# A change to a kernel

A Trainium2 kernel in raw Bass. Each change is traced through the code before it is run; then its result is given, and at the end why.

## The inputs

From the reference program:

~~~python
kernel_name = 'mk_lm_tower_d1_tok_ids1024_r4_347945'
~~~

The reference program's inputs, by name, type and shape:

~~~text
x: int32 [64, 256]
L0_tok_embed_table: float32 [32768, 256]
L0_attn_Wf: float32 [256, 256]
L0_attn_Wi: float32 [256, 256]
L0_attn_Wh: float32 [256, 256]
L0_ffn_fast_b: float32 [16, 16]
L0_ffn_w_fc: float32 [1024, 256]
L0_ffn_w_proj: float32 [256, 1024]
L0_ffn_u: float32 [1024, 16]
L0_ffn_v: float32 [16, 256]
L0_ffn_gate: float32 []
~~~

## The kernel

This version passes the check below. Parts that the changes do not touch are left out, as marked.

~~~python
from contextlib import ExitStack
import concourse.bass as bass
from concourse import mybir
ALU = mybir.AluOpType
ACT = mybir.ActivationFunctionType
AX = mybir.AxisListType.X
F32 = mybir.dt.float32
F16 = mybir.dt.float16
BF16 = mybir.dt.bfloat16
I32 = mybir.dt.int32
P = 128
SEQS, T = 64, 256
D = 256
V = 32768
HID = 1024
R = 16
CHUNK = 512
N = SEQS * T // CHUNK
TILES = CHUNK // P
KD = D // P
FC = HID // P
# ... lines 22 to 27 left out
FIRST_LOOP, LAST_LOOP = 3, N - 4
def build(nc, ids, table, wf, wi, wh, fast_b, w_fc, w_proj, u, v, gate, out):
    ctx = ExitStack()
    with ctx:
        def sb(name, shape, dt=F32):
            return ctx.enter_context(nc.sbuf_tensor(name, shape, dt))
        def sem(name):
            return ctx.enter_context(nc.semaphore(name))
        ident = sb("ident", [P, P])
        w_hi = sb("w_hi", [P, KD, 6, P], F16)
        w_lo = sb("w_lo", [P, KD, 6, P], F16)
        w_back = sb("w_back", [P, 6])
        fc_t = sb("fc_t", [P, KD, HID], BF16)
# ... lines 41 to 46 left out
        idx_all = sb("idx_all", [P, N * TILES], I32)
# ... lines 48 to 51 left out
        h0 = sb("h0", [P, 2, TILES, D])
# ... lines 53 to 81 left out
        fc_a = sb("fc_a", [P, FC, D])
        fc_b = sb("fc_b", [P, FC, D])
        fc_s = sb("fc_s", [P, 3, FC])
        fc_inv = sb("fc_inv", [P, FC])
        pj_raw = sb("pj_raw", [P, KD, HID])
        pj_a = sb("pj_a", [P, KD, HID])
        pj_s = sb("pj_s", [P, 3, KD])
        pj_b = sb("pj_b", [P, KD, P])
        u_raw = sb("u_raw", [P, FC, R])
        u_0 = sb("u_0", [P, FC, R])
        u_1 = sb("u_1", [P, FC, R])
        u_hi = sb("u_hi", [P, FC, R], F16)
        u_parts = sb("u_parts", [P, FC, 2, 2, 2, R])
# ... lines 95 to 106 left out
        v_sb = sb("v_sb", [R, D])
        fb_sb = sb("fb_sb", [R, R])
        fb_t = sb("fb_t", [R, R])
        a_sb = sb("a_sb", [R, D])
        a_sq = sb("a_sq", [R, D])
        a_ss = sb("a_ss", [R, 1])
        a_norm = sb("a_norm", [R, 1])
        a_pow = sb("a_pow", [R, 1], I32)
        a_inv = sb("a_inv", [R, 1])
        a_nb = sb("a_nb", [R, P])
        plus_half = sb("plus_half", [R, 1])
        ones = sb("ones", [P, P])
        a_hi = sb("a_hi", [P, KD, R], F16)
        turned = ctx.enter_context(nc.psum_tensor("turned", [P, 1024], F32))
        y_ps = ctx.enter_context(nc.psum_tensor("y_ps", [P, TILES, D], F32))
        bank = [ctx.enter_context(nc.psum_tensor(f"bank{k}", [P, CHUNK], F32)) for k in range(4)]
        gate_bank = (0, 1, 2, 3, 1, 2)
# ... lines 124 to 137 stand in the diff
        fc_ready, fc_turned, fc_copied, pj_ready, pj_turned, pj_copied, pj_spread = (sem(x) for x in (
            "fc_ready", "fc_turned", "fc_copied", "pj_ready", "pj_turned", "pj_copied", "pj_spread"))
        pool_passed, dve_passed = sem("pool_passed"), sem("dve_passed")
        raw_cleared = sem("raw_cleared")
# ... lines 142 to 151 left out
        x_hi_ready = [sem("x_hi_ready0"), sem("x_hi_ready1")]
        x_lo_ready = [sem("x_lo_ready0"), sem("x_lo_ready1")]
# ... lines 154 to 172 left out
        def wait(eng, s, count):
            if not isinstance(count, int) or count > 0:
                eng.wait_ge(s, count)
        def pass_on(eng, passed, n):
            if not isinstance(n, int):
                eng.sem_inc(passed, 1)
        def steps(eng, step):
# ... lines 180 to 184 left out
            for n in range(LAST_LOOP + 1, N + 1):
                step(n, n // 2, n % 2)
        def known_below(n, limit):
            return not isinstance(n, int) or n < limit
        block = ctx.enter_context(nc.Block())
        @block.sync
        def _(sp):
# ... lines 192 to 194 left out
            sp.dma_start(v_sb[:, :], v[:, :]).then_inc(low_in, 16)
            sp.dma_start(fb_sb[:, :], fast_b[:, :]).then_inc(low_in, 16)
            sp.dma_start(gate_sb[:, :], gate.partition_broadcast(P)).then_inc(low_in, 16)
            sp.dma_start(u_raw[:, :, :], u.rearrange("(g p) r -> p g r", p=P)).then_inc(low_in, 16)
            sp.dma_start(fc_raw[:, :, :], w_fc.rearrange("(g p) d -> p g d", p=P)).then_inc(fc_in, 16)
            sp.dma_start(pj_raw[:, :, :], w_proj.rearrange("(g p) f -> p g f", p=P)).then_inc(pj_in, 16)
            def step(n, h, par):
                if isinstance(n, int) and n == 0:
                    return
                m, even = n - 1, 1 - par
                first = sp.snap(m * CHUNK) if not isinstance(m, int) else m * CHUNK
# ... lines 206 to 209 left out
            for s in stored:
                sp.wait_ge(s, 16 * (N // 2))
        @block.gpsimd
        def _(pool):
            pool.memset(ident[:, :], 0.0).then_inc(blank_ready, 1)
            pool.memset(minus_half[:, :], -0.5).then_inc(consts_ready, 1)
            pool.memset(plus_half[:, :], 0.5).then_inc(consts_ready, 1)
            pool.memset(ones[:, :], 1.0).then_inc(consts_ready, 1)
# ... lines 218 to 227 stand in the diff
                pass_on(pool, pool_passed, c)
                for j in range(TILES):
                    pool.indirect_dma_start(
                        rows_raw[:, par, j, :], None, table,
                        bass.IndirectOffsetOnAxis(ap=idx_now[:, par, j:j + 1], axis=0),
                        bounds_check=V - 1, oob_is_err=False).then_inc(gathered[par], 16)
            def root(k, c):
                pool.wait_ge(moments_ready[k], TILES * (c + 1))
                pass_on(pool, pool_passed, c)
                pool.tensor_scalar(var_eps[k][:, :], moments[k][:, :, 1], EPS, None, ALU.add)\
                    .then_inc(var_ready[k], 1)
# ... lines 239 to 256 stand in the diff
                        wait(pool, scanned, 4 * (n - 1) + 2 * e + 2)
# ... lines 258 to 278 stand in the diff
                    pool.wait_ge(y_scaled, m + 1)
                    pool.tensor_tensor(out_sb[:, 1 - par, :, :], y_sb[:, :, :], h1[:, 1 - par, :, :], ALU.add)\
                        .then_inc(out_ready, 1)
            steps(pool, step)
        @block.scalar
        def _(act):
            for b in range(3):
                act.wait_ge(w_turned, b + 1)
                act.activation(w_hi[:, :, :, :].rearrange("p k g e -> p (k g e)")[:, b * 512:(b + 1) * 512],
                               bank[b][:, :], ACT.Copy).then_inc(w_hi_ready, 1)
            act.wait_ge(fc_in, 16)
            for g in range(FC):
                act.activation(fc_a[:, g, :], fc_raw[:, g, :], ACT.Abs, accum_out=fc_s[:, 0, g:g + 1])\
                    .then_inc(abs_summed, 1)
            act.wait_ge(pj_in, 16)
            for k in range(KD):
                act.activation(pj_a[:, k, :], pj_raw[:, k, :], ACT.Abs, accum_out=pj_s[:, 0, k:k + 1])\
                    .then_inc(abs_summed, 1)
            def x_high(k, c):
                act.wait_ge(x_turned[k], c + 1)
                act.activation(x_hi[k][:, :, :], turned_cols, ACT.Copy).then_inc(x_hi_ready[k], 1)
            x_high(0, 0)
            def low_high(m):
                act.wait_ge(low_done, m + 1)
                wait(act, fc_done, FC * m)
                act.activation(low[:, :], bank[0][:, :], ACT.Copy).then_inc(low_hi_ready, 1)
# ... lines 305 to 311 stand in the diff
                    .then_inc(pj_copied, 1)
            def step(n, h, par):
                m = n - 1
                front = known_below(n, N)
                back = not isinstance(n, int) or n > 0
# ... lines 317 to 321 left out
                if front:
                    for e in range(KD):
                        for q, (dst, func, bias) in enumerate((
# ... lines 325 to 332 left out
                            if q >= 2:
                                wait(act, cand_ready, 2 * (n - 1) + e + 1)
                            act.activation(dst[:, e, :], bank[gate_bank[3 * e + g]][:, :], func, bias=bias,
# ... lines 336 to 348 stand in the diff
                            .then_inc(u_copied, 1)
                for p in range(FC // 2):
                    if back:
                        for f in (2 * p, 2 * p + 1):
                            act.wait_ge(fc_done, FC * m + f + 1)
                            wait(act, sq_ready, 4 * m + p - 1)
                            act.activation(relu[:, p % 2, f % 2, :], bank[fc_bank[f]][:, :], ACT.Relu,
# ... lines 356 to 358 left out
                        act.activation(sq[:, p % 2, :, :], relu[:, p % 2, :, :], ACT.Square)\
                            .then_inc(sq_ready, 1)
                    if p == 1 and known_below(n, N - 1):
                        act.wait_ge(gate_done, 6 * (n + 1))
                        x_high(0, n + 1)
                    if isinstance(n, int) and n == 1:
# ... lines 365 to 368 left out
        def _(pe):
            pe.wait_ge(ident_ready, 1)
            pe.wait_ge(ids_masked, 1)
            pe.transpose(y_ps[:, 0, 0:P], ids_f[:, 3, :], ident[:, :]).then_inc(ids_turned, 1)
            pe.wait_ge(w_scaled, 1)
            for b in range(3):
                for q in range(4):
# ... lines 376 to 390 stand in the diff
                    for j in range(TILES):
                        ins = pe.transpose(turned_cols[:, e, j * P:(j + 1) * P],
                                           normed[k][:, j, e * P:(e + 1) * P], ident[:, :])
                ins.then_inc(x_turned[k], 1)
            turn(0, 0)
            def turn_bound():
                pe.wait_ge(bound_set, 1)
                pe.transpose(y_ps[:, 2, P:D], bound_b[:, :], ident[:, :]).then_inc(bound_spread, 1)
            def spread_proj_scale():
                pe.wait_ge(scales_set, KD)
                for k in range(KD):
# ... lines 402 to 413 stand in the diff
                pe.wait_ge(fc_copied, 4)
                for b in range(2):
                    for q in range(4):
                        ins = pe.transpose(y_half[b][:, q * P:(q + 1) * P],
                                           u_parts[:, 4 * b + q, :, :, :, :].rearrange("p a b c r -> p (a b c r)"),
                                           ident[:, :])
                    ins.then_inc(u_turned, 1)
            def turn_proj(b):
                pe.wait_ge(pj_ready, KD)
# ... lines 423 to 426 left out
                for f in range(2):
                    for k in range(KD):
                        ins = pe.transpose(y_ps[:, 2 * (b % 2) + f, k * P:(k + 1) * P],
                                           pj_raw[:, k, (2 * b + f) * P:(2 * b + f + 1) * P], ident[:, :])
                ins.then_inc(pj_turned, 1)
# ... lines 432 to 437 stand in the diff
                    pe.wait_ge(relu_ready, FC * (n - 2) + 6)
                for k in range(KD):
                    pe.matmul(bank[0][:, :], low_a[:, k, :], x_hi[1][:, k, :], start=(k == 0), stop=False)
                    ins = pe.matmul(bank[0][:, :], low_a[:, k, :], x_lo[1][:, k, :], start=False, stop=(k == KD - 1))
                ins.then_inc(low_done, 1)
            def step(n, h, par):
                m = n - 1
                front = known_below(n, N)
                back = not isinstance(n, int) or n > 0
                if front:
                    pe.wait_ge(x_hi_ready[0], n + 1)
                    pe.wait_ge(x_lo_ready[0], n + 1)
                    for p in range(6):
                        e, g = divmod(p, 3)
                        if p < 4:
                            wait(pe, relu_ready, FC * (n - 2) + (6, 7, 8, 5)[p])
# ... lines 454 to 463 stand in the diff
                        for k in range(KD):
                            for w in (w_hi, w_lo):
                                for x in (x_hi, x_lo):
                                    ins = pe.matmul(bank[gate_bank[p]][:, :], w[:, k, q, :], x[0][:, k, :],
                                                    start=(k == 0 and w is w_hi and x is x_hi),
                                                    stop=(k == KD - 1 and w is w_lo and x is x_lo))
                        ins.then_inc(gate_done, 1)
                        if back and p == 1:
                            pe.wait_ge(h1_ready, n)
# ... lines 473 to 488 stand in the diff
                for f in range(FC):
                    if back:
                        if f == 1:
                            pe.wait_ge(low_ready, m + 1)
                            pe.wait_ge(low_hi_ready, m + 1)
                        elif f > 3:
                            pe.wait_ge(relu_ready, FC * m + f - 3)
                        elif front:
# ... lines 497 to 499 left out
                        dst = bank[fc_bank[f]]
                        for k in range(KD):
                            pe.matmul(dst[:, :], fc_t[:, k, f * P:(f + 1) * P], x_hi[1][:, k, :],
                                      start=(k == 0), stop=False)
                            pe.matmul(dst[:, :], fc_t[:, k, f * P:(f + 1) * P], x_lo[1][:, k, :],
                                      start=False, stop=False)
                        if f == 0:
# ... lines 507 to 513 stand in the diff
                    if isinstance(n, int) and n == 1 and f in (1, 2, 4, 5):
                        turn_proj((1, 2, 4, 5).index(f))
                if front:
                    pe.wait_ge(scanned, 4 * (n + 1))
                    ahead = min(n + 2, N) if isinstance(n, int) else n + 2
                    pe.wait_ge(x_hi_ready[0], ahead)
                    pe.wait_ge(x_lo_ready[0], ahead)
                    for j in range(TILES):
                        for e in range(KD):
                            ins = pe.transpose(turned_rows[:, j, e * P:(e + 1) * P],
                                               hid[:, e, j * P:(j + 1) * P], ident[:, :])
                    ins.then_inc(hid_turned, 1)
                if back:
                    wait(pe, y_scaled, m)
                    if isinstance(n, int) and n == 1:
                        pe.wait_ge(pj_copied, 4)
                    for f in range(FC):
# ... lines 531 to 533 left out
                        for j in range(TILES):
                            for part in (sq_hi, sq_lo):
                                ins = pe.matmul(y_ps[:, j, :], part[:, f, j * P:(j + 1) * P], proj_t[:, f, :],
                                                start=(f == 0 and j % 2 == 0 and part is sq_hi),
                                                stop=(f == FC - 1 and part is sq_lo), skip_group_check=True)
                    ins.then_inc(y_done, 1)
            steps(pe, step)
        @block.vector
        def _(dve):
            chain = [0]
            def mark(ins):
                chain[0] += 1
                return ins.then_inc(dve_chain, 1)
            def settle():
                dve.wait_ge(dve_chain, chain[0])
            dve.wait_ge(ids_in, 16)
            mark(dve.tensor_copy(ids_f[:, 0, :], ids_sb[:, :]))
            settle()
            mark(dve.tensor_scalar(ids_f[:, 1, :], ids_f[:, 0, :], 0.0, float(V), ALU.is_lt, ALU.mult))
            settle()
            mark(dve.tensor_tensor(ids_f[:, 0, :], ids_f[:, 0, :], ids_f[:, 1, :], ALU.add))
            settle()
            mark(dve.tensor_scalar(ids_f[:, 1, :], ids_f[:, 0, :], 0.0, None, ALU.is_ge))
            settle()
            mark(dve.scalar_tensor_tensor(ids_f[:, 2, :], ids_f[:, 0, :], float(V), ids_f[:, 1, :], ALU.is_lt, ALU.mult))
            settle()
            mark(dve.scalar_tensor_tensor(ids_f[:, 1, :], ids_f[:, 0, :], -float(V), ids_f[:, 2, :], ALU.add, ALU.mult))
            settle()
            dve.tensor_scalar(ids_f[:, 3, :], ids_f[:, 1, :], float(V), None, ALU.add).then_inc(ids_masked, 1)
            dve.wait_ge(ids_turned, 1)
            dve.tensor_copy(idx_all[:, :], y_ps[:, 0, 0:P]).then_inc(idx_ready, 1)
            dve.wait_ge(w_in, 48)
            mark(dve.tensor_reduce(w_max[:, :], w_raw[:, :, :], AX, ALU.max, apply_absolute_value=True))
            settle()
            mark(dve.tensor_scalar(w_max[:, :], w_max[:, :], 2.0 ** -60, None, ALU.max))
            settle()
            mark(dve.tensor_scalar(w_pow[:, :], w_max[:, :].bitcast(I32), EXPONENT, None, ALU.bitwise_and))
            settle()
            mark(dve.tensor_scalar(w_back[:, :], w_pow[:, :].bitcast(F32), 1 / W_TOP, None, ALU.mult))
            settle()
            mark(dve.reciprocal(w_inv[:, :], w_back[:, :]))
            settle()
            for g in range(6):
# ... lines 577 to 594 stand in the diff
                dve.tensor_scalar(rows_pos[:, :, :], rows_raw[:, par, :, :], 0.0, FMAX, ALU.max, ALU.min)\
                    .then_inc(raw_split, 1)
                dve.tensor_scalar(rows_neg[:, :, :], rows_raw[:, par, :, :], 0.0, -FMAX, ALU.min, ALU.max)\
                    .then_inc(raw_split, 1)
            def guard_sum(c, par):
                dve.wait_ge(raw_split, 2 * (c + 1))
                dve.tensor_tensor(h0[:, par, :, :], rows_pos[:, :, :], rows_neg[:, :, :], ALU.add).then_inc(h0_ready, 1)
# ... lines 602 to 608 left out
            def normalise(k, c, rows):
                dve.wait_ge(rstd_ready[k], c + 1)
                wait(dve, x_turned[k], c)
                for j in range(TILES):
                    dve.tensor_scalar(normed[k][:, j, :], rows[:, j, :], moments[k][:, j, 0:1],
                                      rstd[k][:, j:j + 1], ALU.subtract, ALU.mult).then_inc(normed_ready[k], 1)
            def x_low(k, c):
                dve.wait_ge(x_hi_ready[k], c + 1)
                dve.tensor_tensor(x_lo[k][:, :, :], turned_cols, x_hi[k][:, :, :], ALU.subtract)\
                    .then_inc(x_lo_ready[k], 1)
            def scale_low_rank():
                dve.wait_ge(a_rooted, 1)
                mark(dve.tensor_scalar(a_norm[:, :], a_norm[:, :], 2.0 ** -60, None, ALU.max))
                settle()
                mark(dve.tensor_scalar(a_pow[:, :], a_norm[:, :].bitcast(I32), EXPONENT, None, ALU.bitwise_and))
                settle()
# ... lines 625 to 635 stand in the diff
                for s in range(2):
                    for q in range(2):
                        mark(dve.tensor_copy(low_av[:, :, s, 0, q, :], a_hi[:, :, :]))
                        mark(dve.tensor_tensor(low_av[:, :, s, 1, q, :], a_cols, a_hi[:, :, :], ALU.subtract))
                settle()
                dve.tensor_copy(a_nb[:, 0:1], a_inv[:, :]).then_inc(low_a_ready, 1)
            def over_rank(column):
                return column.unsqueeze(2).to_broadcast([P, FC, R])
            def prepare_scales():
                dve.wait_ge(abs_summed, FC + KD)
                mark(dve.tensor_scalar(fc_s[:, 0, :], fc_s[:, 0, :], 1 / D, 1e-5, ALU.mult, ALU.max))
                mark(dve.tensor_scalar(pj_s[:, 0, :], pj_s[:, 0, :], 1 / HID, 1e-5, ALU.mult, ALU.max))
                dve.wait_ge(anorm_spread, 1)
                dve.wait_ge(low_in, 64)
                mark(dve.scalar_tensor_tensor(u_0[:, :, :], u_raw[:, :, :], gate_sb[:, :],
                                              y_ps[:, 2, 0:R].unsqueeze(1).to_broadcast([P, FC, R]),
                                              ALU.mult, ALU.mult))
                settle()
                for q, half in ((1, 0.5), (2, -0.5)):
                    mark(dve.tensor_scalar(fc_s[:, q, :], fc_s[:, 0, :], half, None, ALU.mult))
                    mark(dve.tensor_scalar(pj_s[:, q, :], pj_s[:, 0, :], half, None, ALU.mult))
                mark(dve.reciprocal(fc_inv[:, :], fc_s[:, 0, :]))
                mark(dve.tensor_reduce(u_sum[:, :], u_0[:, :, :], AX, ALU.add, apply_absolute_value=True))
                settle()
                mark(dve.tensor_scalar(bound[:, :], u_sum[:, :], 32.0, None, ALU.mult))
                mark(dve.tensor_tensor(u_1[:, :, :], u_0[:, :, :], over_rank(fc_inv[:, :]), ALU.mult))
                settle()
                mark(dve.scalar_tensor_tensor(bound[:, :], fc_s[:, 0, :], 256.0, bound[:, :], ALU.mult, ALU.add))
                mark(dve.tensor_reduce(u_max[:, :], u_1[:, :, :], AX, ALU.max, apply_absolute_value=True))
                settle()
                mark(dve.tensor_reduce(bound_1[:, :], bound[:, :], AX, ALU.max))
                mark(dve.tensor_scalar(u_max[:, :], u_max[:, :], 1 / LOW_TOP, 2.0 ** -10, ALU.mult, ALU.max))
                settle()
                dve.tensor_scalar(bound_b[:, :], ones[:, :], bound_1[:, :], None, ALU.mult).then_inc(bound_set, 1)
                mark(dve.tensor_scalar(u_pow[:, :], u_max[:, :].bitcast(I32), EXPONENT, None, ALU.bitwise_and))
                settle()
                mark(dve.tensor_scalar(u_max[:, :], u_pow[:, :].bitcast(F32), 1 / LOW_TOP, None, ALU.mult))
                settle()
                mark(dve.reciprocal(u_inv[:, :], u_max[:, :]))
                settle()
                for k in range(KD):
                    dve.tensor_scalar(pj_b[:, k, :], ones[:, :], pj_s[:, 0, k:k + 1], None, ALU.mult)\
                        .then_inc(scales_set, 1)
            def cut_fc():
                for g in range(FC):
                    for side, q, beyond in ((fc_a, 2, ALU.is_lt), (fc_b, 1, ALU.is_gt)):
                        dve.tensor_scalar(side[:, g, :], fc_raw[:, g, :], fc_s[:, q, g:g + 1], u_inv[:, g:g + 1],
                                          beyond, ALU.mult).then_inc(fc_cut, 1)
            def split_u():
                mark(dve.scalar_tensor_tensor(u_1[:, :, :], u_1[:, :, :], 1 / LOW_TOP, over_rank(u_inv[:, :]),
                                              ALU.mult, ALU.mult))
                settle()
                mark(dve.tensor_copy(u_hi[:, :, :], u_1[:, :, :]))
                settle()
                for q in range(4):
                    mark(dve.tensor_copy(u_parts[:, :, q // 2, q % 2, 0, :], u_hi[:, :, :]))
                    mark(dve.tensor_tensor(u_parts[:, :, q // 2, q % 2, 1, :], u_1[:, :, :], u_hi[:, :, :], ALU.subtract))
                dve.wait_ge(bound_spread, 1)
                mark(dve.tensor_reduce(bound_2[:, :], y_ps[:, 2, P:D], AX, ALU.max))
                settle()
                mark(dve.tensor_scalar(bound_pow[:, :], bound_2[:, :].bitcast(I32), EXPONENT, None, ALU.bitwise_and))
                settle()
                mark(dve.tensor_scalar(grow[:, :], bound_pow[:, :].bitcast(F32), 1 / RELU_TOP, None, ALU.mult))
                settle()
                mark(dve.reciprocal(shrink[:, :], grow[:, :]))
                mark(dve.tensor_tensor(relu_scale[:, :], fc_s[:, 0, :], u_max[:, :], ALU.mult))
                settle()
                mark(dve.tensor_scalar(relu_scale[:, :], relu_scale[:, :], shrink[:, :], None, ALU.mult))
                mark(dve.tensor_tensor(grow[:, :], grow[:, :], grow[:, :], ALU.mult))
                settle()
                dve.wait_ge(pj_spread, 1)
                dve.tensor_scalar(proj_scale[:, :], y_ps[:, 3, :], grow[:, :], None, ALU.mult).then_inc(u_ready, 1)
            def cut_proj():
                for k in range(KD):
                    dve.tensor_scalar(pj_a[:, k, :], pj_raw[:, k, :], pj_s[:, 2, k:k + 1], None, ALU.is_lt)\
                        .then_inc(pj_cut, 1)
                    dve.tensor_scalar(pj_raw[:, k, :], pj_raw[:, k, :], pj_s[:, 1, k:k + 1], None, ALU.is_gt)\
                        .then_inc(pj_cut, 1)
            guard(0, 64, 0)
# ... lines 715 to 726 stand in the diff
                back = not isinstance(n, int) or n > 0
                def x_low_1(m):
                    wait(dve, fc_done, FC * m)
                    x_low(1, m)
                if known_below(n, N - 1):
# ... lines 732 to 738 stand in the diff
                    dve.wait_ge(gate_taken, 8 * n + 4 * e + 4)
                    wait(dve, value_ready, 2 * (n - 1) + e + 1)
                    dve.tensor_tensor(cand[:, e, :], cand_lin[:, e, :], cand_sig[:, e, :], ALU.max)\
                        .then_inc(cand_ready, 1)
                def scan(e):
                    dve.wait_ge(value_ready, 2 * n + e + 1)
                    wait(dve, hid_turned, n)
                    for s in range(CHUNK // T):
                        at = slice(s * T, (s + 1) * T)
                        dve.tensor_tensor_scan(hid[:, e, at], forget[:, e, at], value[:, e, at], 0.5,
# ... lines 749 to 770 stand in the diff
                        wait(dve, y_done, m)
                        dve.tensor_copy(sq_hi[:, 2 * p:2 * p + 2, :], sq[:, p % 2, :, :]).then_inc(sq_hi_ready, 1)
# ... lines 773 to 779 stand in the diff
                    dve.wait_ge(hid_turned, n + 1)
                    wait(dve, out_ready, n - 1)
                    dve.tensor_tensor(h1[:, par, :, :], turned_rows, h0[:, par, :, :], ALU.add).then_inc(h1_ready, 1)
                    dve.wait_ge(h1_ready, n + 1)
                    measure(1, n, h1[:, par, :, :])
                if known_below(n, N - 2):
# ... lines 786 to 794 stand in the diff
                    dve.wait_ge(u_ready, 1)
                    dve.tensor_tensor(y_sb[:, :, :], y_ps[:, :, :],
                                      proj_scale[:, :].unsqueeze(1).to_broadcast([P, TILES, D]), ALU.mult)\
# ... lines 798 to 817 left out
~~~

## The check

Each version is built for the chip and then run in the instruction-level simulator with its race detector on. The run must end, and the outputs must be finite and agree with the reference within bounds. A version can fail by a data race, a semaphore race, a deadlock, NaN or inf, wrong values, a read of memory that it has not written, or a refusal by the build. The simulator fills memory that was never written with NaN and refuses most reads of bytes that still belong to an earlier tile. The race detector takes semaphore waits and drains, with what follows from them, as order. Queue order serves between TensorE's matmuls and transposes, except in the row-tile case below; on another engine it does not order a compute instruction's write after an earlier compute instruction's read, whatever the distance. It also counts as data races, when nothing orders them, two engines on one PSUM bank and 32-partition quadrant, reads included; two matmuls from different row tiles of one tiling mode into one bank and quadrant; and two Pool instructions in which different Q7 cores both read or both write the same 16 partitions, the cores being counted from each operand's start partition. A wait on an engine's compute instruction covers its earlier compute instructions. Most reads of SBUF or PSUM bytes last written under another tensor's name are refused, padding included.

## Change 1, to the kernel above

~~~diff
--- before.py
+++ after.py
@@ -124,14 +124,15 @@
         fc_bank = (3, 0, 1, 2, 3, 0, 1, 2)
         turned_cols = turned[:, :].rearrange("p (k t) -> p k t", k=KD)
         y_half = [y_ps[:, 2 * b:2 * b + 2, :].rearrange("p j d -> p (j d)") for b in range(2)]
+        fc_area = [turned[:, 0:512], turned[:, 512:1024], y_half[0], turned[:, 0:512]]
         turned_rows = turned[:, :].rearrange("p (j d) -> p j d", j=TILES)
         ids_in, w_in, fc_in, pj_in, low_in = (sem(x) for x in ("ids_in", "w_in", "fc_in", "pj_in", "low_in"))
         blank_ready, ident_ready, consts_ready = sem("blank_ready"), sem("ident_ready"), sem("consts_ready")
         dve_chain = sem("dve_chain")
         ids_turned, idx_ready, ids_masked = sem("ids_turned"), sem("idx_ready"), sem("ids_masked")
         w_scaled, w_turned, w_hi_ready, w_lo_ready = (sem(x) for x in ("w_scaled", "w_turned", "w_hi_ready", "w_lo_ready"))
-        fb_turned, fb_ready, a_ready, a_summed, a_rooted, a_scaled, a_turned, low_a_ready = (sem(x) for x in (
-            "fb_turned", "fb_ready", "a_ready", "a_summed", "a_rooted", "a_scaled", "a_turned", "low_a_ready"))
+        fb_turned, fb_ready, a_ready, a_copied, a_summed, a_rooted, a_scaled, a_turned, low_a_ready = (sem(x) for x in (
+            "fb_turned", "fb_ready", "a_ready", "a_copied", "a_summed", "a_rooted", "a_scaled", "a_turned", "low_a_ready"))
         anorm_spread, bound_set, bound_spread, u_ready, u_turned, u_copied = (sem(x) for x in (
             "anorm_spread", "bound_set", "bound_spread", "u_ready", "u_turned", "u_copied"))
         abs_summed, fc_cut, pj_cut, scales_set = (sem(x) for x in ("abs_summed", "fc_cut", "pj_cut", "scales_set"))
@@ -218,10 +219,11 @@
             pool.wait_ge(blank_ready, 1)
             pool.affine_select(out=ident[:, :], in_=ident[:, :], compare_op=ALU.not_equal, fill=1.0, base=0,
                                pattern=[[-1, P]], channel_multiplier=1).then_inc(ident_ready, 1)
-            def gather(c, h, par):
+            def clear(c, par):
                 wait(pool, raw_split, 2 * (c - 1))
                 pass_on(pool, pool_passed, c)
                 pool.memset(rows_raw[:, par, :, :], 0.0).then_inc(raw_cleared, 1)
+            def gather(c, par):
                 pool.tensor_copy(idx_now[:, par, :], idx_all[:, bass.ds(c * TILES, TILES)]).then_inc(idx_set, 1)
                 pool.wait_ge(raw_cleared, c + 1)
                 pool.wait_ge(idx_set, c + 1)
@@ -239,18 +241,31 @@
                 pool.wait_ge(var_ready[k], c + 1)
                 pool.tensor_tensor(rstd[k][:, :], var_eps[k][:, :], minus_half[:, :], ALU.pow)\
                     .then_inc(rstd_ready[k], 1)
+            clear(0, 0)
+            clear(1, 1)
             pool.wait_ge(idx_ready, 1)
             pool.wait_ge(consts_ready, 3)
-            gather(0, 0, 0)
-            gather(1, 0, 1)
+            gather(0, 0)
+            gather(1, 1)
             root(0, 0)
-            pool.wait_ge(a_summed, 1)
-            pool.tensor_tensor(a_norm[:, :], a_ss[:, :], plus_half[:, :], ALU.pow).then_inc(a_rooted, 1)
-            gather(2, 1, 0)
+            clear(2, 0)
+            gather(2, 0)
+            def subtract_sides():
+                for g in range(FC):
+                    pool.wait_ge(fc_cut, 2 * g + 2)
+                    pool.tensor_tensor(fc_b[:, g, :], fc_b[:, g, :], fc_a[:, g, :], ALU.subtract)\
+                        .then_inc(fc_ready, 1)
+                for k in range(KD):
+                    pool.wait_ge(pj_cut, 2 * k + 2)
+                    pool.tensor_tensor(pj_raw[:, k, :], pj_raw[:, k, :], pj_a[:, k, :], ALU.subtract)\
+                        .then_inc(pj_ready, 1)
             def step(n, h, par):
                 m = n - 1
                 if known_below(n, N - 1):
                     root(0, n + 1)
+                if isinstance(n, int) and n == 0:
+                    pool.wait_ge(a_summed, 1)
+                    pool.tensor_tensor(a_norm[:, :], a_ss[:, :], plus_half[:, :], ALU.pow).then_inc(a_rooted, 1)
                 if known_below(n, N):
                     for e in range(KD):
                         pool.wait_ge(cand_ready, 2 * n + e + 1)
@@ -258,21 +273,15 @@
                         pool.wait_ge(gate_taken, 8 * n + 4 * e + 4)
                         pool.tensor_tensor(value[:, e, :], inp[:, e, :], cand[:, e, :], ALU.mult)\
                             .then_inc(value_ready, 1)
+                        if isinstance(n, int) and (n, e) == (1, 0):
+                            subtract_sides()
                 if isinstance(n, int) and n == 0:
-                    for g in range(FC):
-                        pool.wait_ge(fc_cut, 2 * g + 2)
-                        pool.tensor_tensor(fc_b[:, g, :], fc_b[:, g, :], fc_a[:, g, :], ALU.subtract)\
-                            .then_inc(fc_ready, 1)
                     root(1, n)
                 if known_below(n, N - 3):
-                    gather(n + 3, None, 1 - par)
+                    clear(n + 3, 1 - par)
+                    gather(n + 3, 1 - par)
                 if not isinstance(n, int) or 0 < n < N:
                     root(1, n)
-                if isinstance(n, int) and n == 0:
-                    for k in range(KD):
-                        pool.wait_ge(pj_cut, 2 * k + 2)
-                        pool.tensor_tensor(pj_raw[:, k, :], pj_raw[:, k, :], pj_a[:, k, :], ALU.subtract)\
-                            .then_inc(pj_ready, 1)
                 if not isinstance(n, int) or n > 0:
                     wait(pool, stored[1 - par], (h if par else h - 1) * 16)
                     pool.wait_ge(h1_ready, m + 1)
@@ -305,7 +314,7 @@
             def copy_fc(b):
                 k, g = divmod(4 * b, FC)
                 act.wait_ge(fc_turned, b + 1)
-                act.activation(fc_t[:, k, g * P:(g + 4) * P], y_half[0], ACT.Copy).then_inc(fc_copied, 1)
+                act.activation(fc_t[:, k, g * P:(g + 4) * P], fc_area[b], ACT.Copy).then_inc(fc_copied, 1)
             def copy_proj(b):
                 act.wait_ge(pj_turned, b + 1)
                 act.activation(proj_t[:, 2 * b:2 * b + 2, :], y_ps[:, 2 * (b % 2):2 * (b % 2) + 2, :], ACT.Copy)\
@@ -336,13 +345,21 @@
                                            scale=w_back[:, 2 * g + e:2 * g + e + 1]).then_inc(gate_taken, 1)
                             if back and (e, q) == (0, 1):
                                 columns()
-                            if isinstance(n, int) and n == 1 and (e, q) in ((0, 3), (1, 0), (1, 1), (1, 3)):
-                                copy_fc(((0, 3), (1, 0), (1, 1), (1, 3)).index((e, q)))
+                            if isinstance(n, int) and (n, e, q) == (0, 0, 0):
+                                act.wait_ge(fb_turned, 1)
+                                act.activation(fb_t[:, :], y_ps[0:R, 2, 32:32 + R], ACT.Copy).then_inc(fb_ready, 1)
+                            if isinstance(n, int) and (n, e, q) == (0, 0, 1):
+                                act.wait_ge(a_ready, 1)
+                                act.activation(a_sb[:, :], y_ps[0:R, 1, :], ACT.Copy).then_inc(a_copied, 1)
+                                act.activation(a_sq[:, :], y_ps[0:R, 1, :], ACT.Square, accum_out=a_ss[:, :])\
+                                    .then_inc(a_summed, 1)
                             if back and (e, q) == (1, 0):
                                 low_high(m)
                 elif back:
                     low_high(m)
                 if isinstance(n, int) and n == 1:
+                    for b in range(4):
+                        copy_fc(b)
                     for b in range(2):
                         act.wait_ge(u_turned, b + 1)
                         act.activation(low_u[:, b * 512:(b + 1) * 512], y_half[b], ACT.Copy)\
@@ -376,15 +393,20 @@
                     k, g = divmod(4 * b + q, 6)
                     ins = pe.transpose(bank[b][:, q * P:(q + 1) * P], w_raw[:, g, k * P:(k + 1) * P], ident[:, :])
                 ins.then_inc(w_turned, 1)
-            pe.wait_ge(low_in, 64)
-            pe.transpose(bank[3][0:R, 0:R], fb_sb[:, :], ident[0:R, 0:R]).then_inc(fb_turned, 1)
-            pe.wait_ge(fb_ready, 1)
-            pe.matmul(y_ps[0:R, 1, :], fb_t[:, :], v_sb[:, :], start=True, stop=True).then_inc(a_ready, 1)
-            pe.wait_ge(a_scaled, 2)
-            for k in range(KD):
-                pe.transpose(bank[3][:, 128 + k * R:128 + (k + 1) * R], a_sb[:, k * P:(k + 1) * P], ident[0:R, 0:R])\
-                    .then_inc(a_turned, 1)
-            pe.matmul(y_ps[:, 2, 0:R], a_nb[:, :], ident[0:R, 0:R], start=True, stop=True).then_inc(anorm_spread, 1)
+            def low_rank_product(p):
+                if p == 0:
+                    pe.wait_ge(low_in, 64)
+                    pe.transpose(y_ps[0:R, 2, 32:32 + R], fb_sb[:, :], ident[0:R, 0:R]).then_inc(fb_turned, 1)
+                if p == 1:
+                    pe.wait_ge(fb_ready, 1)
+                    pe.matmul(y_ps[0:R, 1, :], fb_t[:, :], v_sb[:, :], start=True, stop=True).then_inc(a_ready, 1)
+                if p == 5:
+                    pe.wait_ge(a_scaled, 2)
+                    for k in range(KD):
+                        pe.transpose(y_ps[:, 2, 64 + k * R:64 + (k + 1) * R], a_sb[:, k * P:(k + 1) * P],
+                                     ident[0:R, 0:R]).then_inc(a_turned, 1)
+                    pe.matmul(y_ps[:, 2, 0:R], a_nb[:, :], ident[0:R, 0:R], start=True, stop=True)\
+                        .then_inc(anorm_spread, 1)
             def turn(k, c):
                 pe.wait_ge(normed_ready[k], TILES * (c + 1))
                 for e in range(KD):
@@ -402,12 +424,12 @@
                     ins = pe.matmul(y_ps[:, 3, k * P:(k + 1) * P], pj_b[:, k, :], ident[:, :], start=True, stop=True)
                 ins.then_inc(pj_spread, 1)
             def turn_fc(b):
-                if b > 0:
-                    pe.wait_ge(fc_copied, b)
+                if b == 3:
+                    pe.wait_ge(fc_copied, 1)
                 for q in range(4):
                     k, g = divmod(4 * b + q, FC)
                     pe.wait_ge(fc_ready, g + 1)
-                    ins = pe.transpose(y_half[0][:, q * P:(q + 1) * P], fc_b[:, g, k * P:(k + 1) * P], ident[:, :])
+                    ins = pe.transpose(fc_area[b][:, q * P:(q + 1) * P], fc_b[:, g, k * P:(k + 1) * P], ident[:, :])
                 ins.then_inc(fc_turned, 1)
             def turn_u():
                 pe.wait_ge(u_ready, 1)
@@ -432,6 +454,8 @@
             def low_rank(n, m, front):
                 pe.wait_ge(x_hi_ready[1], m + 1)
                 pe.wait_ge(x_lo_ready[1], m + 1)
+                if isinstance(n, int) and n == 1:
+                    pe.wait_ge(low_a_ready, 1)
                 if front:
                     pe.wait_ge(gate_taken, 8 * n + 1)
                 else:
@@ -454,10 +478,7 @@
                             if isinstance(n, int) and n == 1:
                                 pe.wait_ge(gate_taken, 8)
                             if isinstance(n, int) and n == 0:
-                                if p < 3:
-                                    pe.wait_ge(w_lo_ready, 3)
-                                else:
-                                    pe.wait_ge(low_a_ready, 1)
+                                pe.wait_ge(w_lo_ready, 3)
                         else:
                             pe.wait_ge(gate_taken, 8 * n + (2, 4)[p - 4])
                         q = 2 * g + e
@@ -473,16 +494,21 @@
                             turn(1, m)
                         if back and p == 3:
                             low_rank(n, m, True)
-                        if isinstance(n, int) and n == 1 and p >= 2:
-                            turn_fc(p - 2)
+                        if isinstance(n, int) and n == 0:
+                            low_rank_product(p)
                 elif back:
                     pe.wait_ge(h1_ready, n)
                     turn(1, m)
                     low_rank(n, m, False)
                 if isinstance(n, int) and n == 0:
+                    turn(0, 1)
                     turn_bound()
                     spread_proj_scale()
                 if isinstance(n, int) and n == 1:
+                    pe.wait_ge(x_hi_ready[1], 1)
+                    pe.wait_ge(x_lo_ready[1], 1)
+                    for b in range(4):
+                        turn_fc(b)
                     turn_u()
                     pe.wait_ge(u_copied, 2)
                     pe.wait_ge(u_ready, 1)
@@ -507,7 +533,7 @@
                             pe.wait_ge(low_ready, m + 1)
                         pe.matmul(dst[:, :], low_u[:, f * P:(f + 1) * P], low[:, :], start=False, stop=True)\
                             .then_inc(fc_done, 1)
-                    if f == 3 and known_below(n, N - 1):
+                    if f == 3 and known_below(n, N - 1) and not (isinstance(n, int) and n == 0):
                         wait(pe, x_hi_ready[1], n)
                         wait(pe, x_lo_ready[1], n)
                         turn(0, n + 1)
@@ -577,18 +603,6 @@
                 ins = mark(dve.tensor_scalar(w_raw[:, g, :], w_raw[:, g, :], w_inv[:, g:g + 1], None, ALU.mult))
             settle()
             dve.tensor_copy(w_max[:, 0:1], w_inv[:, 0:1]).then_inc(w_scaled, 1)
-            dve.wait_ge(fb_turned, 1)
-            dve.tensor_copy(fb_t[:, :], bank[3][0:R, 0:R]).then_inc(fb_ready, 1)
-            dve.wait_ge(a_ready, 1)
-            mark(dve.tensor_copy(a_sb[:, :], y_ps[0:R, 1, :]))
-            settle()
-            mark(dve.tensor_tensor(a_sq[:, :], a_sb[:, :], a_sb[:, :], ALU.mult))
-            settle()
-            dve.tensor_reduce(a_ss[:, :], a_sq[:, :], AX, ALU.add).then_inc(a_summed, 1)
-            for b in range(3):
-                dve.wait_ge(w_hi_ready, b + 1)
-                whole = [w[:, :, :, :].rearrange("p k g e -> p (k g e)")[:, b * 512:(b + 1) * 512] for w in (w_hi, w_lo)]
-                dve.tensor_tensor(whole[1], bank[b][:, :], whole[0], ALU.subtract).then_inc(w_lo_ready, 1)
             def guard(c, wait_h, par):
                 dve.wait_ge(gathered[par], wait_h)
                 wait(dve, h0_ready, c)
@@ -625,11 +639,12 @@
                 mark(dve.reciprocal(a_inv[:, :], a_pow[:, :].bitcast(F32)))
                 settle()
                 dve.wait_ge(consts_ready, 3)
+                dve.wait_ge(a_copied, 1)
                 dve.tensor_scalar(a_sb[:, :], a_sb[:, :], a_inv[:, :], LOW_TOP, ALU.mult, ALU.mult).then_inc(a_scaled, 1)
                 dve.tensor_scalar(a_nb[:, :], ones[0:R, :], a_pow[:, :].bitcast(F32), None, ALU.mult).then_inc(a_scaled, 1)
             def split_low_rank():
                 dve.wait_ge(a_turned, KD)
-                a_cols = bank[3][:, 128:128 + KD * R].rearrange("p (k r) -> p k r", k=KD)
+                a_cols = y_ps[:, 2, 64:64 + KD * R].rearrange("p (k r) -> p k r", k=KD)
                 mark(dve.tensor_copy(a_hi[:, :, :], a_cols))
                 settle()
                 low_av = low_a[:, :, :].rearrange("p k (s a u r) -> p k s a u r", s=2, a=2, u=2)
@@ -715,12 +730,14 @@
             guard_sum(0, 0)
             dve.wait_ge(h0_ready, 1)
             measure(0, 0, h0[:, 0, :, :])
+            for b in range(3):
+                dve.wait_ge(w_hi_ready, b + 1)
+                whole = [w[:, :, :, :].rearrange("p k g e -> p (k g e)")[:, b * 512:(b + 1) * 512] for w in (w_hi, w_lo)]
+                dve.tensor_tensor(whole[1], bank[b][:, :], whole[0], ALU.subtract).then_inc(w_lo_ready, 1)
             normalise(0, 0, h0[:, 0, :, :])
-            scale_low_rank()
-            x_low(0, 0)
-            split_low_rank()
             guard(1, 64, 1)
             guard_sum(1, 1)
+            x_low(0, 0)
             def step(n, h, par):
                 m = n - 1
                 front = known_below(n, N)
@@ -732,7 +749,7 @@
                     dve.wait_ge(h0_ready, n + 2)
                     measure(0, n + 1, h0[:, 1 - par, :, :])
                 if isinstance(n, int) and n == 0:
-                    prepare_scales()
+                    normalise(0, 1, h0[:, 1, :, :])
                 if back:
                     x_low_1(m)
                 def candidate(e):
@@ -749,22 +766,31 @@
                                                ALU.mult, ALU.add).then_inc(scanned, 1)
                 if front:
                     candidate(0)
-                if known_below(n, N - 1):
+                if isinstance(n, int) and n == 0:
+                    scale_low_rank()
+                elif known_below(n, N - 1):
                     normalise(0, n + 1, h0[:, 1 - par, :, :])
                 if front:
                     scan(0)
-                if isinstance(n, int) and n == 0:
-                    cut_fc()
                 if back:
                     dve.wait_ge(low_hi_ready, m + 1)
                     dve.tensor_tensor(low[64:P, :], bank[0][64:P, :], low[64:P, :], ALU.subtract)\
                         .then_inc(low_ready, 1)
+                if isinstance(n, int) and n == 1:
+                    cut_fc()
+                    split_u()
                 if known_below(n, N - 2):
                     guard(n + 2, 64 * (h + 2), par)
                 if front:
                     candidate(1)
                 if front:
                     scan(1)
+                if isinstance(n, int) and n == 0:
+                    x_low(0, 1)
+                    split_low_rank()
+                    prepare_scales()
+                if isinstance(n, int) and n == 1:
+                    cut_proj()
                 for p in range(FC // 2):
                     if back:
                         dve.wait_ge(sq_ready, 4 * m + p + 1)
@@ -773,7 +799,7 @@
                         dve.wait_ge(sq_hi_ready, 4 * m + p + 1)
                         dve.tensor_tensor(sq_lo[:, 2 * p:2 * p + 2, :], sq[:, p % 2, :, :],
                                           sq_hi[:, 2 * p:2 * p + 2, :], ALU.subtract).then_inc(sq_lo_ready, 1)
-                    if p == 1 and known_below(n, N - 1):
+                    if p == 1 and known_below(n, N - 1) and not (isinstance(n, int) and n == 0):
                         dve.wait_ge(gate_done, 6 * (n + 1))
                         x_low(0, n + 1)
                 if front:
@@ -786,9 +812,6 @@
                     guard_sum(n + 2, par)
                 if front:
                     normalise(1, n, h1[:, par, :, :])
-                if isinstance(n, int) and n == 0:
-                    split_u()
-                    cut_proj()
                 if back:
                     dve.wait_ge(y_done, m + 1)
                     wait(dve, out_ready, m)
~~~

### Trace

1. The hunks, in order.
- Names: `fc_area` over `turned` and `y_half[0]`; a new semaphore `a_copied`.
- Pool: `gather` is split into `clear` (memset of `rows_raw`) and `gather`. The `a_norm` root moves into step 0. `subtract_sides()` takes the `fc_b` and `pj_raw` subtractions to `(n, e) == (1, 0)`.
- ACT: `copy_fc` reads `fc_area[b]` and runs after the gates of step 1. The `fb_t`, `a_sb` and `a_sq`/`a_ss` work comes to ACT in step 0.
- PE: the low-rank products go to p = 0, 1, 5 of step 0, in `y_ps`. `low_rank` waits for `low_a_ready`. `turn(0, 1)` moves before `turn_bound`, and `turn_fc` after the gates of step 1.
- DVE: the fb/a code is removed, and the `w_lo` subtraction comes after `measure(0, 0)`. `normalise(0, 1)`, `scale_low_rank`, `x_low(0, 1)`, `split_low_rank`, `prepare_scales`, `cut_fc`, `split_u` and `cut_proj` are rearranged over steps 0 and 1.

2. Pool prologue. `clear(0, 0)` and `clear(1, 1)` have wait counts of at most 0, so `raw_cleared` is 2. `gather(0, 0)` needs 1 and `gather(1, 1)` needs 2. `clear(2, 0)` waits for `raw_split` 2, which `guard(0, 64, 0)` gives after its gather has landed. `rows_raw[:, 0]` and `idx_now[:, 0]` are therefore free for reuse. Closed by `wait(pool, raw_split, 2 * (c - 1))`.

3. DVE prologue. `w_lo` reads banks 0 to 2 after `w_hi_ready` 1 to 3, and PE's first gate in each waits for `w_lo_ready` 3. `measure(0, 1)` rewrites `moments[0]`, which `normalise(0, 0)` reads. Is that write ordered? `x_low(0, 0)` stands between them and waits for `x_hi_ready[0]` 1, which needs `x_turned[0]` 1, which needs `normed_ready[0]` 4. Ordered.

4. Step 0, fb and a.
- PE p = 0 waits for `low_in` 64 and transposes to `y_ps[0:R, 2, 32:48]`. ACT, after (0, 0), waits for `fb_turned` 1, reads that, and gives `fb_ready` 1.
- PE p = 1 waits for `fb_ready` and writes `y_ps[0:R, 1, :]`, the other `y_ps` bank. ACT, after (0, 1), waits for `a_ready`, then copies and squares.
- PE p = 4 needs `gate_taken` 2, and ACT's second gate comes after `fb_ready` only, so no cycle forms.
- Pool does `root(0, 1)`, fed by `measure(0, 1)`, then waits for `a_summed` and gives `a_rooted`.
- DVE does `normalise(0, 1)`, `candidate(0)` (`gate_taken` 4), then `scale_low_rank`, which waits for `a_rooted` and `a_copied`. PE p = 5 waits for `a_scaled` 2 after its gate matmuls. This progresses.
- PSUM to SBUF on ACT is legal, and `fb_t` is written before PE reads it.

5. Does the `anorm_spread` matmul (`y_ps[:, 2, 0:R]`) collide with DVE's read of `y_ps[:, 2, 64:96]` in `split_low_rank`? Both are in one bank, and `a_turned` 2 alone does not cover the matmul. But `x_low(0, 1)` precedes it and waits for `x_hi_ready[0]` 2. ACT gives that after `x_turned[0]` 2, from `turn(0, 1)`, which PE issues after the matmul. The Trainium skill's PSUM page says matmul writes land in issue order, so the matmul has finished. The next write to that bank, `turn_bound`, waits for `bound_set`, given after the settled reads. No conflict.

6. `x_low(0, 1)` lost its own `gate_done` 6 wait. ACT takes `act.wait_ge(gate_done, 6 * (n + 1))` before `x_high(0, 1)`, so PE's reads of `x_lo[0]` are over. `turned` is rewritten by the hid transposes only after `x_hi_ready[0]` and `x_lo_ready[0]` reach 2. `turn_bound` and `spread_proj_scale` are fed by `prepare_scales`, which needs nothing later from PE. Step 0 completes: `value_ready` is 2, and `cand_ready` is 2.

7. Step 1, DVE in program order:
- `measure(0, 2)`, `x_low_1(0)`, `candidate(0)` (`cand_ready` 3), `normalise(0, 2)`
- `scan(0)`, which waits for `value_ready` 2 + 0 + 1 = 3
- the `low` subtraction, `cut_fc()` (`fc_cut` to 16), `split_u()`
- `guard(3, ...)`, `candidate(1)` (`cand_ready` 4)
- `scan(1)`, which waits for `value_ready` 2 + 1 + 1 = 4
- then `cut_proj()`, which raises `pj_cut` to 4

8. Step 1, Pool in program order:
- `root(0, 2)`
- e = 0: `cand_ready` 3, then `value[:, 0, :]`, so `value_ready` becomes 3
- at once `if isinstance(n, int) and (n, e) == (1, 0): subtract_sides()`. Its g loop waits for `fc_cut` 2, 4, ..., 16, all met by `cut_fc` in front of `scan(1)`. Its k loop starts with `pool.wait_ge(pj_cut, 2 * k + 2)`, that is `pj_cut` 2
- e = 1: `value[:, 1, :]`, which would bring `value_ready` to 4

9. Can anything break the circle? Pool stands at `pj_cut` >= 2 with `value_ready` at 3. DVE stands at `value_ready` >= 4, in front of `cut_proj()`. In the printed code `pj_cut` is raised only inside `cut_proj`, whose step 0 call is removed and whose only remaining call is the `n == 1` one after `scan(1)`. `value_ready` is raised only by Pool's product: two in step 0, one so far in step 1. Step 1 is unrolled, since `FIRST_LOOP` is 3, so the integer test holds. Each engine runs its stream in order. Before the change, the pj subtraction came after both values of step 0 and after `root(1, n)`, behind no pending product, and could be met.

10. Remaining places.
- ACT can take its eight gates of step 1, since `cand_ready` 2 suffices, and low_high gets `low_done` 1.
- PE then runs `turn_fc(0)` to `turn_fc(3)`. The fc areas are freed by the x waits, and `fc_area[3]` by `fc_copied` 1.
- `turn_u` gets `u_ready` from `split_u`. PE later needs `pj_ready` 2 in `turn_proj`, which never comes, so it stops too.
- `split_u` reads the second `y_ps` bank while `turn_fc(2)` may write the first. These are different banks.

11. Weighing. The accesses in steps 2 to 6 are ordered, and no memory fault showed before step 1. The Pool/DVE circle over `pj_cut` and `value_ready` lies on every schedule, since each wait is absolute. The forecast is that the run stops in step 1 with Pool at `pj_cut` and DVE at `value_ready` 4, before any output of the first chunk can be finished.

Verdict before the run: it deadlocks (chance of passing: 2 in 100).

### Result

The version deadlocked.

~~~text
DeadlockException: Deadlock detected!
simulate(): machine quiescent with 11 timeline(s) still parked — deadlock:
  Core 0: PL waits for DVE, DVE waits for PL.
  The program has branches, so an instruction said to be still to come may never run.
  Core 0: PL is stuck at I-230 (TensorTensor, kernel.py:260): pj_cut (Sem133) is 0 and must be >= 2. DVE I-3426 (TensorScalarPtr, kernel.py:725) would add 1, but comes 3 instructions after I-3423, where DVE is stuck; 3 more instructions would add to it.
  Core 0: DVE is stuck at I-3423 (EventSemaphore, just before kernel.py:765): value_ready (Sem169) is 3 and must be >= 4. PL I-236 (TensorTensor, kernel.py:274) would add 1, but comes 3 instructions after I-230, where PL is stuck; 12 more instructions would add to it.
  Core 0: SP is stuck at I-63 (DMACopy, kernel.py:208): out_ready (Sem183) is 0 and must be >= 1. PL I-260 (TensorTensor, kernel.py:289) would add 1, but comes 18 instructions after I-230, where PL is stuck; 7 more instructions would add to it.
  Core 0: ACT is st
~~~

## Trying a fix

Steps 8 and 9 found this. PL I-230 is the first `pj_raw` subtraction, with `pj_cut` 0 of 2; DVE I-3423 is `scan(1)`, with `value_ready` 3 of 4. `cut_proj` must precede `scan(1)`; moving it keeps `subtract_sides` early. The message is cut at ACT.

~~~diff
--- before.py
+++ after.py
@@ -780,4 +780,5 @@
                     cut_fc()
                     split_u()
+                    cut_proj()
                 if known_below(n, N - 2):
                     guard(n + 2, 64 * (h + 2), par)
@@ -790,6 +791,4 @@
                     split_low_rank()
                     prepare_scales()
-                if isinstance(n, int) and n == 1:
-                    cut_proj()
                 for p in range(FC // 2):
                     if back:
~~~

`cut_proj` waits for no semaphore and its scales were settled in step 0, so `pj_cut` reaches 4 with `value_ready` at 3. Pool then finishes both loops and forms the second product, which frees `scan(1)`; `turn_proj` gets `pj_ready` 2. The new place adds no PSUM access. What remains is a second fault that the stop hid, in `turn_fc` over `turned`, `turn_u` or the left-out copies. The printed waits cover these areas, so passing is likely. Chance of passing: 88 in 100.

The patched version passed the check.

The pass confirms that the circle is cured and that no second fault stood behind it in the check; it was not run on a chip. "`cut_proj` must precede `scan(1)`" is too strong: Pool's `pj_cut` loop could instead follow the e = 1 product. The place chosen keeps `subtract_sides()` whole and gives up the late `cut_proj`: its four cuts now stand ahead of `guard(3, ...)`, `candidate(1)` and `scan(1)`.

## Why change 1 failed

Each engine runs its own stream in order, so a wait can be met only if its increment stands behind nothing that needs the waiter's later work. Before the change, the proj subtraction followed both products of step 0 and `root(1, n)`, which kept these lines safe. A chip would hang too: the Trainium skill's page on debugging hangs lists unsatisfiable semaphore waits, and its PSUM page calls the VectorE and GpSimdE queues strict FIFO.

The trace in hindsight. The forecast before the run was right, and steps 8 and 9 decided it. Step 10 has one false clause: "The fc areas are freed by the x waits". This holds for the areas in `turned`, but `fc_area[2]` is `y_half[0]`. Its last readers are the ACT instructions that raise `a_copied` and `a_summed`. PE is ordered behind them through `a_summed`, `a_rooted` and `a_scaled` 2, so it is still safe. The patched version keeps the accesses of steps 2 to 6 and passes the check, which settles those doubts for the simulator.

To carry over. When waiting work is moved between two products in one engine's stream, list for each of its waits the waits that the producing engine must pass first. One helper with two loops may fit a place for its first semaphore and deadlock there on its second.
